# A change to a kernel

A Trainium2 kernel in raw Bass. Each change is traced through the code before it is run; then its result is given, and at the end why.

## The inputs

From the reference program:

~~~python
kernel_name = 'mk_gnn_ffn_d1_gnn_r16_6a6ccc'
~~~

The reference program's inputs, by name, type and shape:

~~~text
x: float32 [3125, 768]
src: int32 [50000]
dst: int32 [50000]
L0_gnn_W0: float32 [768, 768]
L0_gnn_al0: float32 [12, 64]
L0_gnn_ar0: float32 [12, 64]
L0_gnn_b0: float32 [768]
L0_gnn_W1: float32 [768, 768]
L0_gnn_al1: float32 [12, 64]
L0_gnn_ar1: float32 [12, 64]
L0_gnn_b1: float32 [768]
L0_gnn_W2: float32 [768, 768]
L0_gnn_al2: float32 [1, 768]
L0_gnn_ar2: float32 [1, 768]
L0_gnn_b2: float32 [768]
L0_ffn_Wr: float32 [8, 768]
L0_ffn_Wi: float32 [8, 192, 768]
L0_ffn_bi: float32 [8, 192]
L0_ffn_Wo: float32 [8, 768, 192]
L0_ffn_bo: float32 [8, 768]
~~~

## The kernel

This version passes the check below. Parts that the changes do not touch are left out, as marked.

~~~python
from contextlib import ExitStack
import concourse.bass as bass
from concourse import mybir
F32 = mybir.dt.float32
BF16 = mybir.dt.bfloat16
I32 = mybir.dt.int32
U32 = mybir.dt.uint32
ALU = mybir.AluOpType
ACT = mybir.ActivationFunctionType
AX_X = mybir.AxisListType.X
P = 128
N, D = 3125, 768
NE = 50000
NB = -(-N // P)
NPAD = NB * P
LAST = N - (NB - 1) * P
KC = D // P
ET = -(-NE // P)
HEADS = (12, 12, 1)
HMAX = max(HEADS)
G = 5
NBUF = 3
U = G * NBUF
V = -(-(ET + NB - 1) // U) * U
NG = V // G
NI = NG // NBUF
ROW = D + HMAX
HALF = D // 2
EX, FF = 8, 192
F = EX * FF
FC = F // P
NO_NODE = -1.0
SLOPE = 0.2
EPS = 1e-5
class Chain:
    def __init__(self, eng, sem):
        self.eng, self.sem, self.base, self.turns = eng, sem, 0, 0
    def link(self, instruction):
        instruction.then_inc(self.sem, 1)
        self.base += 1
        self.eng.wait_ge(self.sem, self.base + self.turns)
    def enter(self, turn, per):
        self.start, self.per, self.turns = self.base, per, turn * per
    def leave(self, trips):
        assert self.base - self.start == self.per, (self.base - self.start, self.per)
        self.turns, self.base = 0, self.start + trips * self.per
# ... lines 47 to 50 left out
        self.turn = c // 2 if i is None else i + c // 2
        self.reuse = i is not None or c >= 2
        self.rows = LAST if i is None and c == NB - 1 else P
        self.fixed = i is None
    def row0(self):
        return self.n * P
def gnn_ffn(nc, x, src, dst, gnn, ffn, out):
    with ExitStack() as ctx:
        def sb(name, shape, dt=F32):
            return ctx.enter_context(nc.sbuf_tensor(name, shape, dt))
        def sem(name):
            return ctx.enter_context(nc.semaphore(name))
        edges = nc.dram_tensor("edges", (ET, 2 * P), I32, kind="Internal").ap()
        table = [nc.dram_tensor(f"table{l}", (NPAD, D + h), F32, kind="Internal").ap() for l, h in enumerate(HEADS)]
        mixed = [nc.dram_tensor(f"mixed{l}", (NPAD, D), F32, kind="Internal").ap() for l in range(3)]
        PS = ctx.enter_context(nc.psum_tensor("PS", [P, 8, 512], F32))
        arena = sb("arena", [P, U * ROW])
        W = sb("W", [P, 3, KC, D + 2 * HMAX])
        WoT = sb("WoT", [P, FC, D])
# ... lines 70 to 83 left out
        src_k = sb("src_k", [P, V], I32)
        dst_k = sb("dst_k", [P, V])
        b_k = sb("b_k", [1, V + 1], I32)
        odd_k = sb("odd_k", [1, 2, V], I32)
        ends = sb("ends", [1, NB], I32)
        erm = sb("erm", [P, NB, 2 * HMAX])
        ert = sb("ert", [P, NB, HMAX])
        gm = sb("gm", [P, HMAX])
        gmb = sb("gmb", [P, 2, HMAX])
        S = sb("S", [P, NBUF, G, P])
        ST = sb("ST", [P, NBUF, G, P])
        wt = sb("wt", [P, NBUF, G, HMAX])
        wu = sb("wu", [P, NBUF, G, HMAX])
        stage = sb("stage", [P, U], I32)
# ... lines 98 to 103 left out
        def rows_buf(j, q, width=D):
            return arena[:, (2 * j + q) * D:(2 * j + q) * D + width]
        def zr(q, width):
            return arena[:, 12 * D + q * (D + 2 * HMAX):12 * D + q * (D + 2 * HMAX) + width]
        in0, in1, in2, xr, xT, x2 = (lambda q, j=j: rows_buf(j, q) for j in range(6))
        hid = ST[:, :, :, :].rearrange("p a b c -> p (a b c)")
        hg = S[:, :, :, :].rearrange("p a b c -> p (a b c)")
# ... lines 111 to 127 left out
        s_or = sem("s_or"); s_or_st = [sem("s_or_st0"), sem("s_or_st1")]
        s_dve = sem("s_dve"); s_acts = sem("s_acts"); s_pool = sem("s_pool"); s_close = sem("s_close"); s_tick_dve = sem("s_tick_dve")
        AHEAD = U
        def sweep_nodes(eng, begin, end, chain=None, per=0):
            begin(Block(0))
            for c in (0, 1):
                begin(Block(c + 1))
                end(Block(c))
            trips = (NB - 5) // 2
            with eng.Fori(1, 1 + trips) as i:
                if chain:
                    chain.enter(i - 1, per)
                for c in (0, 1):
                    begin(Block(c + 1, i))
                    end(Block(c, i))
            if chain:
                chain.leave(trips)
            for c in (NB - 3, NB - 2):
                begin(Block(c + 1))
                end(Block(c))
            end(Block(NB - 1))
        def free_again(eng, b, sem, l):
            if b.reuse:
                eng.wait_ge(sem, b.n + (NB * l - 1))
        def z_width(l):
            return D + 2 * HEADS[l]
        def flat_banks(b):
            return PS[:, b:b + 2, :].rearrange("p b n -> p (b n)")
        def edge_heads(l, jj):
            w = D + HEADS[l]
            return arena[:, 0:U * w].rearrange("p (u n) -> p u n", u=U)[:, jj * G:(jj + 1) * G, D:w]
        def bk_f():
            return arena[:, 9700:9700 + V]
        def ert_flat(l):
            return ert[:, :, :].rearrange("p b h -> p (b h)")[:, 0:NB * HEADS[l]]
        def wcount():
            return arena[0:125, 400 * 24:401 * 24]
        def tk_row():
            return arena[0:1, U * ROW - V:U * ROW]
        def rows_f():
            return arena[:, 4 * 2 * P:8 * 2 * P]
        def wo_rows(h):
            return arena[:, (4 + 2 * (h % 2)) * D:(6 + 2 * (h % 2)) * D]
        def wr_rows():
            return expert_rows[0:EX, 0:D]
        def bi_rows():
            return expert_rows[0:FC, D:D + P]
        def erm_flat(l):
            return erm[:, :, :].rearrange("p b h -> p (b h)")[:, 0:NB * 2 * HEADS[l]]
        block = ctx.enter_context(nc.Block())
        @block.sync
        def _(sp):
# ... lines 180 to 190 left out
            def load(l):
                last = l == 3
                def begin(b):
                    free_again(sp, b, s_in_used, l)
                    ins = []
                    if l == 0 or last:
                        to = in2 if last else in0
                        ins.append((to(b.q)[0:b.rows], x[bass.ds(b.row0(), b.rows), :]))
                    if l:
                        ins.append((in0(b.q), mixed[l - 1][bass.ds(b.row0(), P), :]))
                        ins.append((in1(b.q), table[l - 1][bass.ds(b.row0(), P), 0:D]))
                    for o, i in ins:
                        sp.dma_start(o, i).then_inc(s_in[b.q], 16)
                return begin
            def store(l):
                def end(b):
                    sp.wait_ge(s_zr, b.n + (NB * l + 1))
                    sp.dma_start(table[l][bass.ds(b.row0(), P), :],
                                 zr(b.q, D + HEADS[l])).then_inc(s_stored[b.q], 16)
                return end
            def store_out(b):
                sp.wait_ge(s_or, b.n + 1)
                sp.dma_start(out[bass.ds(b.row0(), b.rows), :], zr(b.q, D)[0:b.rows]).then_inc(s_or_st[b.q], 16)
            for l in range(4):
                if l == 0:
                    sp.wait_ge(s_waug, 3)
                if l:
                    sp.wait_ge(s_sums_st, 16 * NB * l)
                    sp.dma_start(bias[:, :], gnn[3 * 0 + l - 1]["b"].partition_broadcast(P)).then_inc(s_bias, 16)
                sweep_nodes(sp, load(l), store(l) if l < 3 else store_out)
                if l == 2:
                    sp.wait_ge(s_stored[0], 16 * (NB // 2 + 1) * 3)
                    sp.wait_ge(s_stored[1], 16 * (NB // 2) * 3)
                    for u in range(12):
                        if u >= 2:
# ... lines 226 to 233 left out
                    def sums_out(n, q):
                        sp.wait_ge(s_sums, n + (NB * l + 1))
                        sp.dma_start(mixed[l][bass.ds(n * P, P), :],
                                     sums[:, q, :]).then_inc(s_sums_st, 16)
                        sp.wait_ge(s_sums_st, 16 * n + 16 * (NB * l + 1))
                        sp.sem_inc(s_sums_free, 1)
                    with sp.Fori(0, NB // 2) as i:
                        for c in (0, 1):
                            sums_out(i * 2 + c, (NB * l + c) % 2)
                    sums_out(NB - 1, (NB * l + NB - 1) % 2)
            sp.wait_ge(s_or_st[0], 16 * (NB // 2 + 1))
            sp.wait_ge(s_or_st[1], 16 * (NB // 2))
        @block.gpsimd
        def _(pool):
            pc = Chain(pool, s_pool)
            pc.link(nc.gpsimd.memset(src_k[0:1, 0:P], 0))
            nc.gpsimd.memset(src_k[0:1, P:2 * P], int(NO_NODE)).then_inc(s_const, 3)
            pc.link(nc.gpsimd.memset(ident[:, :], 0.0))
            nc.gpsimd.affine_select(out=ident[:, :], in_=ident[:, :], compare_op=ALU.not_equal, fill=1.0, base=0,
                                    pattern=[[-1, P]], channel_multiplier=1).then_inc(s_const, 1)
            nc.gpsimd.memset(ones[:, :], 1.0).then_inc(s_const, 1)
            nc.gpsimd.memset(zeros[:, :], 0.0).then_inc(s_const, 1)
            nc.gpsimd.memset(zeros_h[:, :], 0.0).then_inc(s_const, 1)
            nc.gpsimd.memset(eps[:, 0:1], EPS).then_inc(s_const, 1)
            nc.gpsimd.memset(eps[:, 1:2], -1.0).then_inc(s_const, 1)
            nc.gpsimd.iota(iota_i[:, :], pattern=[[1, V]], base=0, channel_multiplier=0).then_inc(s_const, 1)
            pc.link(nc.gpsimd.memset(expert_of[:, :], 1.0))
            pc.link(nc.gpsimd.affine_select(out=expert_of[:, :], in_=expert_of[:, :], compare_op=ALU.is_ge, fill=0.0,
                                            base=0, pattern=[[1, F]], channel_multiplier=-FF))
            nc.gpsimd.affine_select(out=expert_of[:, :], in_=expert_of[:, :], compare_op=ALU.is_ge, fill=0.0,
                                    base=FF - 1, pattern=[[-1, F]], channel_multiplier=FF).then_inc(s_const, 1)
            ek = arena[:, 0:4 * 2 * P].bitcast(I32)
            tki = gate[:, 0:4].bitcast(U32)
            pool.wait_ge(s_pad, 16 * 6)
            pool.wait_ge(s_tki, 2)
            pool.sem_inc(s_tick)
            for c in range(4):
                n = min(P, V - c * P)
                nc.gpsimd.indirect_dma_start(ek[0:n, c * 2 * P:(c + 1) * 2 * P], None, edges[:, :],
                                             bass.IndirectOffsetOnAxis(tki[0:n, c:c + 1], 0)).then_inc(s_rows_k, 16)
            for l in range(3):
                pool.wait_ge(s_stored[0], 16 * (NB // 2 + 1) * (l + 1))
                pool.wait_ge(s_stored[1], 16 * (NB // 2) * (l + 1))
                pool.wait_ge(s_tab, NB * (l + 1))
                pool.wait_ge(s_tables, 1)
                if l == 2:
                    pool.wait_ge(s_wT, 24)
                pool.sem_inc(s_tick)
                with pool.Fori(0, NI) as i:
                    for jj in range(NBUF):
                        pool.wait_ge(s_agg, U * i + (G * (jj + 1) + V * l))
                        pool.sem_inc(s_tick)
                        nc.gpsimd.tensor_copy(stage[:, jj * G:(jj + 1) * G],
                                              src_k[:, bass.ds(i * U + jj * G, G)]).then_inc(s_staged, 1)
                        pool.wait_ge(s_staged, NBUF * i + (jj + 1 + NG * l))
                        pool.sem_inc(s_tick)
                        for j in range(jj * G, (jj + 1) * G):
                            w = D + HEADS[l]
                            nc.gpsimd.indirect_dma_start(
                                arena[:, j * w:(j + 1) * w], None, table[l][:, :],
                                bass.IndirectOffsetOnAxis(stage[:, j:j + 1].bitcast(U32), 0)).then_inc(s_z[j], 16)
        @block.scalar
        def _(act):
            ac = Chain(act, s_acts)
            for l in range(3):
                act.dma_start(W[:, l, :, 0:D], gnn[l]["W"].rearrange("(k p) n -> p k n", p=P)).then_inc(s_w[l], 16)
            act.dma_start(bo_sb[:, :], ffn["bo"]).then_inc(s_cload, 16)
            act.dma_start(expert_rows[0:EX, 0:D], ffn["Wr"]).then_inc(s_cload, 16)
            act.dma_start(expert_rows[:, D:D + P], ffn["bi"].rearrange("e f -> (e f)").rearrange("(c p) -> c p", p=P)).then_inc(s_cload, 16)
            albc = [arena[:, (8 + j) * D:(9 + j) * D] for j in range(2)]
            for l in range(3):
# ... lines 305 to 310 left out
            def make_xT(l, banks):
                def xt(b):
                    act.wait_ge(s_xTp, b.n + (NB * l + 1))
                    if l < 3:
                        free_again(act, b, s_zp, l)
                    else:
                        free_again(act, b, s_op, 0)
                    nc.scalar.activation(xT(b.q), banks(b.q)[:, 0:D], ACT.Copy).then_inc(s_xT, 1)
                return xt
            def std(b, k):
                act.wait_ge(s_stat, b.n + (NB * k + 1))
                nc.scalar.activation(stats[:, b.q, 14:15], stats[:, b.q, 13:14], ACT.Sqrt,
                                     bias=eps[:, 0:1]).then_inc(s_std, 1)
            def node_sweep(l):
                xt = make_xT(l, lambda q: flat_banks(2 * q))
                def begin(b):
                    if l == 0:
                        std(b, 0)
                    else:
                        act.wait_ge(s_stat, b.n + (NB * l + 1))
                        ac.link(nc.scalar.activation(in1(b.q), in1(b.q), ACT.Exp))
                        nc.scalar.activation(in1(b.q), in1(b.q), ACT.Identity, bias=eps[:, 1:2]).then_inc(s_std, 1)
                    xt(b)
                def end(b):
                    act.wait_ge(s_zp, b.n + (NB * l + 1))
                    if b.reuse:
                        act.wait_ge(s_stored[b.q], 16 * b.turn + 16 * (NB // 2 + (1 - b.q)) * l)
                    free_again(act, b, s_tab, l)
                    nc.scalar.activation(zr(b.q, z_width(l)), flat_banks(4 + 2 * b.q)[:, 0:z_width(l)],
                                         ACT.Copy).then_inc(s_zr, 1)
                sweep_nodes(act, begin, end, ac if l else None, 2)
            def ffn_weights():
                for u in range(24):
                    if u < 12:
                        at, frm = rows_buf(u % 2, 0), ffn["Wi"].rearrange("e f d -> (e f) d")[u * P:(u + 1) * P, :]
                        to = WiT[:, :, u * P:(u + 1) * P]
                    else:
                        h, half = divmod(u - 12, 2)
                        to = WoT[:, half * 6:half * 6 + 6, h * P:(h + 1) * P]
                    act.wait_ge(s_wT, u + 1)
                    nc.scalar.activation(to, flat_banks(2 * (u % 2))[:, 0:D].rearrange("p (k f) -> p k f", k=6),
                                         ACT.Copy).then_inc(s_wcp, 1)
            def edge_sweep(l):
                H = HEADS[l]
                def copy_ST(g, jj):
                    act.wait_ge(s_STp, g + (NG * l + 1))
                    nc.scalar.activation(ST[:, jj, :, :].rearrange("p g e -> p (g e)"), flat_banks(4)[:, 0:G * P],
                                         ACT.Copy).then_inc(s_ST, 1)
                def body(i, last):
                    for jj in range(NBUF):
                        g = NBUF * i + jj
                        act.wait_ge(s_pre, g + (NG * l + 1))
                        nc.scalar.activation(edge_heads(l, jj), wt[:, jj, :, 0:H], ACT.Exp).then_inc(s_exp, 1)
                        if not (last and jj == NBUF - 1):
                            copy_ST(g + 1, (jj + 1) % NBUF)
                copy_ST(0, 0)
                with act.Fori(0, NI - 1) as i:
                    body(i, False)
                body(NI - 1, True)
# ... lines 370 to 372 left out
                    ffn_weights()
                edge_sweep(l)
            xt = make_xT(3, lambda q: flat_banks(0))
            def begin(b):
                std(b, 3)
                xt(b)
            def end(b):
                for grp in range(3):
                    m = 3 * b.n + grp
                    act.wait_ge(s_hp, m + 1)
                    if b.reuse or b.n or grp >= 2:
                        act.wait_ge(s_hg, m - 1)
                    half = (b.q + grp) % 2
                    for c in range(4):
                        o = nc.scalar.activation(hid[:, half * 512 + c * P:half * 512 + (c + 1) * P],
                                                 PS[:, 2 + half, c * P:(c + 1) * P], ACT.Gelu,
                                                 bias=bi_col[:, 4 * grp + c:4 * grp + c + 1])
                    o.then_inc(s_gelu, 1)
                    if grp == 0:
                        act.wait_ge(s_d, b.n + 1)
                        nc.scalar.activation(gate[:, 1:2], gate[:, 0:1], ACT.Exp).then_inc(s_e, 1)
                        act.wait_ge(s_gTp, b.n + 1)
                        nc.scalar.activation(gT[:, b.q, :], PS[0:EX, 7, P:2 * P], ACT.Copy).then_inc(s_gT, 1)
            sweep_nodes(act, begin, end)
        @block.tensor
        def _(pe):
            pe.sem_inc(s_agg, AHEAD)
# ... lines 400 to 417 left out
            def turn_rows(l, banks):
                def turn(b):
                    pe.wait_ge(s_rows, b.n + (NB * l + 1))
                    if l < 3:
                        free_again(pe, b, s_xT, l)
                    elif b.reuse or b.n:
                        pe.wait_ge(s_xT, b.n + NB * l)
                    for k in range(KC):
                        o = nc.tensor.transpose(banks(b.q)[:, k * P:(k + 1) * P], xr(b.q)[:, k * P:(k + 1) * P],
                                                ident[:, :])
                    o.then_inc(s_xTp, 1)
                return turn
            def node_sweep(l):
                def end(b):
                    pe.wait_ge(s_xT, b.n + (NB * l + 1))
                    free_again(pe, b, s_zr, l)
                    for k in range(KC):
                        lhsT = xT(b.q)[:, k * P:(k + 1) * P]
                        nc.tensor.matmul(PS[:, 4 + 2 * b.q, :], lhsT, W[:, l, k, 0:512], start=(k == 0), stop=(k == KC - 1))
                        o = nc.tensor.matmul(PS[:, 5 + 2 * b.q, 0:z_width(l) - 512], lhsT, W[:, l, k, 512:z_width(l)],
                                             start=(k == 0), stop=(k == KC - 1))
                    o.then_inc(s_zp, 1)
                pe.wait_ge(s_waug, l + 1)
                if l:
                    pe.wait_ge(s_acc_free, 2 + NB * l)
                sweep_nodes(pe, turn_rows(l, lambda q: flat_banks(2 * q)), end)
                H = HEADS[l]
                pe.wait_ge(s_zr, NB * (l + 1))
                pe.wait_ge(s_tab, NB * (l + 1))
                nc.tensor.transpose(PS[0:H, 7, 0:P], gm[:, 0:H], ident[:, :]).then_inc(s_gmT, 1)
                pe.wait_ge(s_diag, l + 1)
                nc.tensor.matmul(PS[:, 7, P:P + H], ones[0:H, :], gmb[0:H, 0, 0:H], start=True, stop=True).then_inc(s_gmB, 1)
            def ffn_weights():
                for u in range(24):
                    if u < 12:
                        frm = lambda k: rows_buf(u % 2, 0)[:, k * P:(k + 1) * P]
                        pe.wait_ge(s_wld[u % 2], 16 * (u // 2 + 1))
                    else:
                        h, half = divmod(u - 12, 2)
                        frm = lambda k: wo_rows(h)[:, (half * 6 + k) * P:(half * 6 + k + 1) * P]
                        if half == 0:
                            pe.wait_ge(s_wol[h % 2], 16 * (h // 2 + 1))
                    if u >= 2:
                        pe.wait_ge(s_wcp, u - 1)
                    for k in range(6):
                        o = nc.tensor.transpose(flat_banks(2 * (u % 2))[:, k * P:(k + 1) * P], frm(k), ident[:, :])
                    o.then_inc(s_wT, 1)
            def edge_sweep(l):
                H = HEADS[l]
                for bank in range(4):
                    nc.tensor.matmul(PS[:, bank, :], zeros_h[:, 0:P], zeros_h[:, :], start=True, stop=True)
                def turn_S(g, jj):
                    pe.wait_ge(s_S, g + (NG * l + 1))
                    for j in range(G):
                        o = nc.tensor.transpose(flat_banks(4)[:, j * P:(j + 1) * P], S[:, jj, j, :], ident[:, :])
                    o.then_inc(s_STp, 1)
                def er_of_edges(g, i, jj):
                    pe.wait_ge(s_ST, g + (NG * l + 1))
                    for j in range(G):
                        b = pe.value_load(b_k[0:1, bass.ds(g * G + j, 1)], min_val=0, max_val=NB - 1)
                        o = nc.tensor.matmul(PS[:, 6, (jj * G + j) * 2 * H:(jj * G + j + 1) * 2 * H], ST[:, jj, j, :],
                                             erm_flat(l)[:, bass.ds(b * (2 * H), 2 * H)], start=True, stop=True)
                    o.then_inc(s_er, 1)
                def add_up(g, jj, j):
                    k = g * G + j
                    w = D + H
                    slot = jj * G + j
                    b = pe.value_load(b_k[0:1, bass.ds(k, 1)], min_val=0, max_val=NB - 1)
                    odd = pe.value_load(odd_k[0:1, l % 2, bass.ds(k, 1)], min_val=0, max_val=1)
                    pe.wait_ge(s_msg, k + (V * l + 1))
                    pe.wait_ge(s_acc_free, b + (NB * l + 1))
                    flat = PS[:, :, :].rearrange("p b n -> p (b n)")
                    nc.tensor.matmul(flat[:, bass.ds(odd * 1024, HALF)], S[:, jj, j, :], arena[:, slot * w:slot * w + HALF],
                                     start=False, stop=True, skip_group_check=True)
                    nc.tensor.matmul(flat[:, bass.ds(odd * 1024 + 512, HALF + H)], S[:, jj, j, :],
                                     arena[:, slot * w + HALF:(slot + 1) * w],
                                     start=False, stop=True, skip_group_check=True).then_inc(s_agg, 1)
                def body(i, last):
                    for jj in range(NBUF):
                        g = NBUF * i + jj
                        if not (last and jj == NBUF - 1):
                            er_of_edges(g + 1, i, (jj + 1) % NBUF)
                        for j in range(G):
                            if j == G - 1 and not (last and jj >= NBUF - 2):
                                turn_S(g + 2, (jj + 2) % NBUF)
                            add_up(g, jj, j)
                pe.wait_ge(s_erm, l + 1)
                turn_S(0, 0)
                er_of_edges(0, 0, 0)
                turn_S(1, 1)
                with pe.Fori(0, NI - 1) as i:
                    body(i, False)
                body(NI - 1, True)
            for l in range(3):
                node_sweep(l)
                if l == 2:
# ... lines 514 to 519 left out
            for k in range(KC):
                nc.tensor.transpose(PS[:, 2, k * EX:(k + 1) * EX], wr_rows()[:, k * P:(k + 1) * P], ident[0:EX, 0:EX])
            nc.tensor.transpose(PS[:, 3, 0:FC], bi_rows(), ident[0:FC, 0:FC]).then_inc(s_wT, 1)
            pe.wait_ge(s_wcp, 26)
            def end(b):
                pe.wait_ge(s_xT, b.n + (NB * 3 + 1))
                if b.reuse or b.n:
                    pe.wait_ge(s_g, b.n)
                for k in range(KC):
                    o = nc.tensor.matmul(PS[:, 7, 0:EX], xT(b.q)[:, k * P:(k + 1) * P], WrT[:, k * EX:(k + 1) * EX],
                                         start=(k == 0), stop=(k == KC - 1))
                o.then_inc(s_lg, 1)
                def up(grp):
                    m = 3 * b.n + grp
                    if b.reuse or b.n or grp >= 2:
                        pe.wait_ge(s_gelu, m - 1)
                    for c in range(4):
                        for k in range(KC):
                            f = (4 * grp + c) * P
                            o = nc.tensor.matmul(PS[:, 2 + (b.q + grp) % 2, c * P:(c + 1) * P], WiT[:, k, f:f + P],
                                                 xT(b.q)[:, k * P:(k + 1) * P], start=(k == 0), stop=(k == KC - 1))
                    o.then_inc(s_hp, 1)
                def spread(grp):
                    if b.reuse or b.n or grp:
                        pe.wait_ge(s_hg, 3 * b.n + grp)
                    for c in range(4):
                        f = (4 * grp + c) * P
                        o = nc.tensor.matmul(PS[:, 4, c * P:(c + 1) * P], expert_of[:, f:f + P], gT[:, b.q, :],
                                             start=True, stop=True)
                    o.then_inc(s_gx, 1)
                def down(grp):
                    pe.wait_ge(s_hg, 3 * b.n + grp + 1)
                    for c in range(4 * grp, 4 * grp + 4):
                        nc.tensor.matmul(PS[:, 5, :], hg[:, c * P:(c + 1) * P], WoT[:, c, 0:512], start=(c == 0), stop=False)
                        o = nc.tensor.matmul(PS[:, 6, 0:D - 512], hg[:, c * P:(c + 1) * P], WoT[:, c, 512:D],
                                             start=(c == 0), stop=False)
                    return o
                up(0)
                pe.wait_ge(s_g, b.n + 1)
                nc.tensor.transpose(PS[0:EX, 7, P:2 * P], gate[:, 32:32 + EX], ident[:, :]).then_inc(s_gTp, 1)
                up(1)
                pe.wait_ge(s_gT, b.n + 1)
                spread(0)
                up(2)
                spread(1)
                if b.reuse or b.n:
                    pe.wait_ge(s_or, b.n)
                down(0)
                spread(2)
                down(1)
                down(2)
                nc.tensor.matmul(PS[:, 5, :], gT[:, b.q, :], bo_sb[:, 0:512], start=False, stop=True)
                nc.tensor.matmul(PS[:, 6, 0:D - 512], gT[:, b.q, :], bo_sb[:, 512:D], start=False, stop=True).then_inc(s_op, 1)
            sweep_nodes(pe, turn, end)
        @block.vector
        def _(dve):
            dc = Chain(dve, s_dve)
# ... lines 577 to 606 left out
            link(nc.vector.tensor_tensor(tk_row(), iota_f[0:1, :], bk_f()[0:1, :], ALU.subtract))
            nc.vector.tensor_scalar(tk_row(), tk_row(), float(ET - 1), None, ALU.min).then_inc(s_prep, 1)
            link(nc.vector.tensor_copy(b_k[0:1, 0:V], bk_f()[0:1, :]))
            link(nc.vector.memset(b_k[0:1, V:V + 1], NB))
            link(nc.vector.tensor_scalar(odd_k[0:1, 0, :], b_k[0:1, 0:V], 1, None, ALU.bitwise_and))
            link(nc.vector.tensor_scalar(odd_k[0:1, 1, :], odd_k[0:1, 0, :], 1, None, ALU.bitwise_xor))
            link(nc.vector.tensor_copy(ends[0:1, 0:NB - 1], enter[0:1, :]))
            link(nc.vector.memset(ends[0:1, NB - 1:NB], V))
            dve.wait_ge(s_tk, 1)
            nc.vector.tensor_copy(gate[:, 0:3].bitcast(U32), PS[:, 1, 0:3]).then_inc(s_tki, 1)
            nc.vector.tensor_copy(gate[0:V - 3 * P, 3:4].bitcast(U32), PS[0:V - 3 * P, 1, 3:4]).then_inc(s_tki, 1)
            dve.wait_ge(s_rows_k, 16 * 4)
            nc.vector.tensor_copy(rows_f(), arena[:, 0:4 * 2 * P].bitcast(I32)).then_inc(s_rows_f, 1)
            dve.wait_ge(s_turned, 1)
            link(nc.vector.tensor_copy(src_k[:, :], PS[:, 2, 0:V]))
# ... lines 622 to 626 left out
            for l in range(3):
                H = HEADS[l]
# ... lines 629 to 643 left out
            def layernorm(b, rows, k, used):
                st = stats[:, b.q, :]
                nc.vector.bn_stats(st[:, 0:6], rows[:, 0:HALF])
                link(nc.vector.bn_stats(st[:, 6:12], rows[:, HALF:D]))
                dve.sem_inc(s_tick_dve)
                nc.vector.bn_aggr(st[:, 12:14], st[:, 0:12]).then_inc(s_stat, 1)
                dve.wait_ge(s_std, b.n + (NB * k + 1))
                link(nc.vector.reciprocal(st[:, 15:16], st[:, 14:15]))
                o = nc.vector.tensor_scalar(xr(b.q), rows, st[:, 12:13], st[:, 15:16], ALU.subtract, ALU.mult)
                return o
            def node_sweep(l):
                H = HEADS[l]
                def begin(b):
                    in_ready(b, l)
                    free_again(dve, b, s_xTp, l)
                    if l == 0:
                        link(layernorm(b, in0(b.q), 0, None))
                    else:
                        u, m = in0(b.q), in1(b.q)
                        link(nc.vector.tensor_tensor(u, u, m, ALU.add))
                        link(nc.vector.tensor_tensor(u, u, bias[:, :], ALU.add))
                        nc.vector.tensor_scalar(m, u, 0.0, None, ALU.min).then_inc(s_stat, 1)
                        dve.wait_ge(s_std, b.n + (NB * l + 1))
                        link(nc.vector.scalar_tensor_tensor(out=xr(b.q), in0=u, scalar=0.0, in1=m,
                                                            op0=ALU.max, op1=ALU.add))
                    dve.sem_inc(s_rows, 1)
                    dve.sem_inc(s_in_used, 1)
                def end(b):
                    dve.wait_ge(s_zr, b.n + (NB * l + 1))
                    nc.vector.tensor_copy(ert_flat(l)[:, bass.ds(b.n * H, H)], zr(b.q, D + 2 * H)[:, D + H:D + 2 * H])
                    link(nc.vector.tensor_tensor(gm[0:b.rows, 0:H], gm[0:b.rows, 0:H], zr(b.q, D + H)[0:b.rows, D:D + H],
                                                 ALU.max))
                    dve.sem_inc(s_tab, 1)
                link(nc.vector.memset(gm[:, :], -3.0e38))
                if l:
                    dve.wait_ge(s_bias, 16 * l)
                sweep_nodes(dve, begin, end, dc, 2 * ((3 if l == 0 else 3) + 1))
                dve.wait_ge(s_gmT, l + 1)
                link(nc.vector.tensor_reduce(gmb[0:H, 1, 0:1], PS[0:H, 7, 0:P], AX_X, ALU.max))
                nc.vector.tensor_scalar(gmb[0:H, 0, 0:H], ident[0:H, 0:H], gmb[0:H, 1, 0:1], None,
                                        ALU.mult).then_inc(s_diag, 1)
                dve.wait_ge(s_gmB, l + 1)
                e3 = erm_flat(l).rearrange("p (b h) -> p b h", b=NB)
                ert3 = ert_flat(l).rearrange("p (b h) -> p b h", b=NB)
                link(nc.vector.tensor_copy(e3[:, :, 0:H], ert3))
                link(nc.vector.tensor_tensor(ert3, ert3, PS[:, 7, P:P + H].unsqueeze(1).broadcast_to([P, NB, H]), ALU.add))
                nc.vector.scalar_tensor_tensor(out=e3[:, :, H:2 * H], in0=ert3, scalar=SLOPE, in1=ert3,
                                               op0=ALU.mult, op1=ALU.max).then_inc(s_erm, 1)
            def edge_sweep(l):
                H = HEADS[l]
# ... lines 694 to 749 left out
                def body(i, last):
                    for jj in range(NBUF):
                        g = NBUF * i + jj
                        exponents(g, i, jj)
                        if not (last and jj == NBUF - 1):
                            one_hots(g + 1, (jj + 1) % NBUF)
                        weigh(g, jj)
                        if jj or not isinstance(i, int) or i:
                            close_blocks(g - 1)
# ... lines 759 to 772 left out
            def begin(b):
                in_ready(b, 3)
                free_again(dve, b, s_xTp, 3)
                free_again(dve, b, s_or, 0)
                u = in0(b.q)
                link(nc.vector.tensor_tensor(u, u, in1(b.q), ALU.add))
                link(nc.vector.tensor_tensor(u, u, bias[:, :], ALU.add))
                link(nc.vector.tensor_tensor(x2(b.q), u, in2(b.q), ALU.add))
                link(layernorm(b, x2(b.q), 3, None))
                dve.sem_inc(s_rows, 1)
                dve.sem_inc(s_in_used, 1)
            def end(b):
                dve.wait_ge(s_lg, b.n + 1)
                if b.reuse or b.n:
                    dve.wait_ge(s_gTp, b.n)
                lg, top = gate[:, 8:16], gate[:, 16:24]
                link(nc.vector.tensor_copy(lg, PS[:, 7, 0:EX]))
                dve.sem_inc(s_tick_dve)
                link(nc.vector.max(top, lg))
                dve.sem_inc(s_tick_dve)
                link(nc.vector.max_index(gate_i[:, :], top, lg))
                nc.vector.tensor_tensor(gate[:, 0:1], top[:, 1:2], top[:, 0:1], ALU.subtract).then_inc(s_d, 1)
                link(nc.vector.tensor_copy(gate[:, 24:32], gate_i[:, :]))
                dve.wait_ge(s_e, b.n + 1)
                link(nc.vector.tensor_scalar(gate[:, 2:3], gate[:, 1:2], 1.0, None, ALU.add))
                link(nc.vector.reciprocal(gate[:, 3:4], gate[:, 2:3]))
                link(nc.vector.tensor_tensor(gate[:, 4:5], gate[:, 1:2], gate[:, 3:4], ALU.mult))
                link(nc.vector.tensor_scalar(gate[:, 40:48], iota_row[:, 0:EX], gate[:, 24:25], gate[:, 3:4],
                                             ALU.is_equal, ALU.mult))
                link(nc.vector.tensor_scalar(gate[:, 48:56], iota_row[:, 0:EX], gate[:, 25:26], gate[:, 4:5],
                                             ALU.is_equal, ALU.mult))
                link(nc.vector.tensor_tensor(gate[:, 32:40], gate[:, 40:48], gate[:, 48:56], ALU.add))
                dve.sem_inc(s_g, 1)
                for grp in range(3):
                    m = 3 * b.n + grp
                    dve.wait_ge(s_gelu, m + 1)
                    dve.wait_ge(s_gx, m + 1)
                    if grp == 0 and (b.reuse or b.n):
                        dve.wait_ge(s_op, b.n)
                    half = (b.q + grp) % 2
                    nc.vector.tensor_tensor(hg[:, grp * 512:(grp + 1) * 512], hid[:, half * 512:(half + 1) * 512],
                                            PS[:, 4, :], ALU.mult).then_inc(s_hg, 1)
                dve.wait_ge(s_op, b.n + 1)
                if b.reuse:
                    dve.wait_ge(s_or_st[b.q], 16 * b.turn)
                nc.vector.tensor_tensor(zr(b.q, D), x2(b.q), flat_banks(5)[:, 0:D], ALU.add).then_inc(s_or, 1)
            dve.wait_ge(s_bias, 16 * 3)
            sweep_nodes(dve, begin, end, dc, 2 * (3 + 3 + 10))
_INS = ["x", "src", "dst"] + [f"L0_gnn_{n}{i}" for i in range(3) for n in ("W", "al", "ar", "b")] + [
    f"L0_ffn_{n}" for n in ("Wr", "Wi", "bi", "Wo", "bo")]
def kernel(**inputs):
    import numpy as _np
    import concourse.bacc as _bacc
    from concourse.bass_utils import run_bass_kernel_spmd as _run
    nc = _bacc.Bacc("TRN2", target_bir_lowering=False, num_devices=1)
    arrays, args = {}, {}
    for name in _INS:
        a = _np.ascontiguousarray(inputs[name])
        arrays[f"in_{name}"] = a
        args[name] = nc.dram_tensor(f"in_{name}", a.shape, mybir.dt.from_np(a.dtype), kind="ExternalInput").ap()
    out = nc.dram_tensor("out_0", (N, D), F32, kind="ExternalOutput").ap()
    gnn = [{n: args[f"L0_gnn_{n}{i}"] for n in ("W", "al", "ar", "b")} for i in range(3)]
    ffn = {n: args[f"L0_ffn_{n}"] for n in ("Wr", "Wi", "bi", "Wo", "bo")}
    gnn_ffn(nc, args["x"], args["src"], args["dst"], gnn, ffn, out)
    r = _run(nc, [arrays], core_ids=[0])
    return r.results[0]["out_0"]
~~~

## The check

Each version is built for the chip and then run in the instruction-level simulator with its race detector on. The run must end, and the outputs must be finite and agree with the reference within bounds. A version can fail by a data race, a semaphore race, a deadlock, NaN or inf, wrong values, a read of memory that it has not written, or a refusal by the build. The simulator fills memory that was never written with NaN and refuses most reads of bytes that still belong to an earlier tile.

## Change 1, to the kernel above

~~~diff
--- before.py
+++ after.py
@@ -84,7 +84,7 @@
         src_k = sb("src_k", [P, V], I32)
         dst_k = sb("dst_k", [P, V])
         b_k = sb("b_k", [1, V + 1], I32)
-        odd_k = sb("odd_k", [1, 2, V], I32)
+        b_g = sb("b_g", [1, NG, 12], I32)
         ends = sb("ends", [1, NB], I32)
         erm = sb("erm", [P, NB, 2 * HMAX])
         ert = sb("ert", [P, NB, HMAX])
@@ -128,24 +128,21 @@
         s_or = sem("s_or"); s_or_st = [sem("s_or_st0"), sem("s_or_st1")]
         s_dve = sem("s_dve"); s_acts = sem("s_acts"); s_pool = sem("s_pool"); s_close = sem("s_close"); s_tick_dve = sem("s_tick_dve")
         AHEAD = U
-        def sweep_nodes(eng, begin, end, chain=None, per=0):
-            begin(Block(0))
-            for c in (0, 1):
-                begin(Block(c + 1))
-                end(Block(c))
+        def sweep_nodes(eng, stages, chain=None, per=0):
+            def steps(i, ts):
+                for t in ts:
+                    for stage, lead in stages:
+                        if i is not None or 0 <= t + lead < NB:
+                            stage(Block(t + lead, i))
+            steps(None, range(-max(lead for _, lead in stages), 2))
             trips = (NB - 5) // 2
             with eng.Fori(1, 1 + trips) as i:
                 if chain:
                     chain.enter(i - 1, per)
-                for c in (0, 1):
-                    begin(Block(c + 1, i))
-                    end(Block(c, i))
+                steps(i, (0, 1))
             if chain:
                 chain.leave(trips)
-            for c in (NB - 3, NB - 2):
-                begin(Block(c + 1))
-                end(Block(c))
-            end(Block(NB - 1))
+            steps(None, range(NB - 3, NB))
         def free_again(eng, b, sem, l):
             if b.reuse:
                 eng.wait_ge(sem, b.n + (NB * l - 1))
@@ -202,22 +199,13 @@
                     for o, i in ins:
                         sp.dma_start(o, i).then_inc(s_in[b.q], 16)
                 return begin
-            def store(l):
-                def end(b):
-                    sp.wait_ge(s_zr, b.n + (NB * l + 1))
-                    sp.dma_start(table[l][bass.ds(b.row0(), P), :],
-                                 zr(b.q, D + HEADS[l])).then_inc(s_stored[b.q], 16)
-                return end
-            def store_out(b):
-                sp.wait_ge(s_or, b.n + 1)
-                sp.dma_start(out[bass.ds(b.row0(), b.rows), :], zr(b.q, D)[0:b.rows]).then_inc(s_or_st[b.q], 16)
             for l in range(4):
                 if l == 0:
                     sp.wait_ge(s_waug, 3)
                 if l:
                     sp.wait_ge(s_sums_st, 16 * NB * l)
                     sp.dma_start(bias[:, :], gnn[3 * 0 + l - 1]["b"].partition_broadcast(P)).then_inc(s_bias, 16)
-                sweep_nodes(sp, load(l), store(l) if l < 3 else store_out)
+                sweep_nodes(sp, [(load(l), 0)])
                 if l == 2:
                     sp.wait_ge(s_stored[0], 16 * (NB // 2 + 1) * 3)
                     sp.wait_ge(s_stored[1], 16 * (NB // 2) * 3)
@@ -241,8 +229,6 @@
                         for c in (0, 1):
                             sums_out(i * 2 + c, (NB * l + c) % 2)
                     sums_out(NB - 1, (NB * l + NB - 1) % 2)
-            sp.wait_ge(s_or_st[0], 16 * (NB // 2 + 1))
-            sp.wait_ge(s_or_st[1], 16 * (NB // 2))
         @block.gpsimd
         def _(pool):
             pc = Chain(pool, s_pool)
@@ -271,7 +257,19 @@
                 n = min(P, V - c * P)
                 nc.gpsimd.indirect_dma_start(ek[0:n, c * 2 * P:(c + 1) * 2 * P], None, edges[:, :],
                                              bass.IndirectOffsetOnAxis(tki[0:n, c:c + 1], 0)).then_inc(s_rows_k, 16)
+            def store(l):
+                def run(b):
+                    pool.wait_ge(s_zr, b.n + (NB * l + 1))
+                    pool.sem_inc(s_tick)
+                    nc.gpsimd.dma_start(table[l][bass.ds(b.row0(), P), :],
+                                        zr(b.q, D + HEADS[l])).then_inc(s_stored[b.q], 16)
+                return run
+            def store_out(b):
+                pool.wait_ge(s_or, b.n + 1)
+                pool.sem_inc(s_tick)
+                nc.gpsimd.dma_start(out[bass.ds(b.row0(), b.rows), :], zr(b.q, D)[0:b.rows]).then_inc(s_or_st[b.q], 16)
             for l in range(3):
+                sweep_nodes(pool, [(store(l), 0)])
                 pool.wait_ge(s_stored[0], 16 * (NB // 2 + 1) * (l + 1))
                 pool.wait_ge(s_stored[1], 16 * (NB // 2) * (l + 1))
                 pool.wait_ge(s_tab, NB * (l + 1))
@@ -292,6 +290,9 @@
                             nc.gpsimd.indirect_dma_start(
                                 arena[:, j * w:(j + 1) * w], None, table[l][:, :],
                                 bass.IndirectOffsetOnAxis(stage[:, j:j + 1].bitcast(U32), 0)).then_inc(s_z[j], 16)
+            sweep_nodes(pool, [(store_out, 0)])
+            pool.wait_ge(s_or_st[0], 16 * (NB // 2 + 1))
+            pool.wait_ge(s_or_st[1], 16 * (NB // 2))
         @block.scalar
         def _(act):
             ac = Chain(act, s_acts)
@@ -323,22 +324,21 @@
                                      bias=eps[:, 0:1]).then_inc(s_std, 1)
             def node_sweep(l):
                 xt = make_xT(l, lambda q: flat_banks(2 * q))
-                def begin(b):
+                def finish_rows(b):
                     if l == 0:
                         std(b, 0)
                     else:
                         act.wait_ge(s_stat, b.n + (NB * l + 1))
                         ac.link(nc.scalar.activation(in1(b.q), in1(b.q), ACT.Exp))
                         nc.scalar.activation(in1(b.q), in1(b.q), ACT.Identity, bias=eps[:, 1:2]).then_inc(s_std, 1)
-                    xt(b)
-                def end(b):
+                def copy_z(b):
                     act.wait_ge(s_zp, b.n + (NB * l + 1))
                     if b.reuse:
                         act.wait_ge(s_stored[b.q], 16 * b.turn + 16 * (NB // 2 + (1 - b.q)) * l)
                     free_again(act, b, s_tab, l)
                     nc.scalar.activation(zr(b.q, z_width(l)), flat_banks(4 + 2 * b.q)[:, 0:z_width(l)],
                                          ACT.Copy).then_inc(s_zr, 1)
-                sweep_nodes(act, begin, end, ac if l else None, 2)
+                sweep_nodes(act, [(finish_rows, 2), (xt, 1), (copy_z, 0)], ac if l else None, 2)
             def ffn_weights():
                 for u in range(24):
                     if u < 12:
@@ -373,10 +373,7 @@
                     ffn_weights()
                 edge_sweep(l)
             xt = make_xT(3, lambda q: flat_banks(0))
-            def begin(b):
-                std(b, 3)
-                xt(b)
-            def end(b):
+            def hidden(b):
                 for grp in range(3):
                     m = 3 * b.n + grp
                     act.wait_ge(s_hp, m + 1)
@@ -393,7 +390,7 @@
                         nc.scalar.activation(gate[:, 1:2], gate[:, 0:1], ACT.Exp).then_inc(s_e, 1)
                         act.wait_ge(s_gTp, b.n + 1)
                         nc.scalar.activation(gT[:, b.q, :], PS[0:EX, 7, P:2 * P], ACT.Copy).then_inc(s_gT, 1)
-            sweep_nodes(act, begin, end)
+            sweep_nodes(act, [(hidden, 0), (lambda b: std(b, 3), 1), (xt, 1)])
         @block.tensor
         def _(pe):
             pe.sem_inc(s_agg, AHEAD)
@@ -428,19 +425,23 @@
                     o.then_inc(s_xTp, 1)
                 return turn
             def node_sweep(l):
-                def end(b):
-                    pe.wait_ge(s_xT, b.n + (NB * l + 1))
-                    free_again(pe, b, s_zr, l)
-                    for k in range(KC):
+                def product(b, ks):
+                    for k in ks:
                         lhsT = xT(b.q)[:, k * P:(k + 1) * P]
                         nc.tensor.matmul(PS[:, 4 + 2 * b.q, :], lhsT, W[:, l, k, 0:512], start=(k == 0), stop=(k == KC - 1))
                         o = nc.tensor.matmul(PS[:, 5 + 2 * b.q, 0:z_width(l) - 512], lhsT, W[:, l, k, 512:z_width(l)],
                                              start=(k == 0), stop=(k == KC - 1))
-                    o.then_inc(s_zp, 1)
+                    return o
+                def first_half(b):
+                    pe.wait_ge(s_xT, b.n + (NB * l + 1))
+                    free_again(pe, b, s_zr, l)
+                    product(b, range(KC // 2))
+                def second_half(b):
+                    product(b, range(KC // 2, KC)).then_inc(s_zp, 1)
                 pe.wait_ge(s_waug, l + 1)
                 if l:
                     pe.wait_ge(s_acc_free, 2 + NB * l)
-                sweep_nodes(pe, turn_rows(l, lambda q: flat_banks(2 * q)), end)
+                sweep_nodes(pe, [(first_half, 0), (turn_rows(l, lambda q: flat_banks(2 * q)), 1), (second_half, 0)])
                 H = HEADS[l]
                 pe.wait_ge(s_zr, NB * (l + 1))
                 pe.wait_ge(s_tab, NB * (l + 1))
@@ -471,19 +472,21 @@
                     for j in range(G):
                         o = nc.tensor.transpose(flat_banks(4)[:, j * P:(j + 1) * P], S[:, jj, j, :], ident[:, :])
                     o.then_inc(s_STp, 1)
-                def er_of_edges(g, i, jj):
+                def blocks_of(g):
+                    return nc.values_load_multi_w_load_instructions(
+                        b_g[0:1, bass.ds(g, 1), 0:G].rearrange("o g j -> o (g j)"), engines=[mybir.EngineType.PE],
+                        min_val=0, max_val=NB - 1)[1]
+                def er_of_edges(g, jj, blocks):
                     pe.wait_ge(s_ST, g + (NG * l + 1))
-                    for j in range(G):
-                        b = pe.value_load(b_k[0:1, bass.ds(g * G + j, 1)], min_val=0, max_val=NB - 1)
+                    for j, b in enumerate(blocks):
                         o = nc.tensor.matmul(PS[:, 6, (jj * G + j) * 2 * H:(jj * G + j + 1) * 2 * H], ST[:, jj, j, :],
                                              erm_flat(l)[:, bass.ds(b * (2 * H), 2 * H)], start=True, stop=True)
                     o.then_inc(s_er, 1)
-                def add_up(g, jj, j):
+                def add_up(g, jj, j, b):
                     k = g * G + j
                     w = D + H
                     slot = jj * G + j
-                    b = pe.value_load(b_k[0:1, bass.ds(k, 1)], min_val=0, max_val=NB - 1)
-                    odd = pe.value_load(odd_k[0:1, l % 2, bass.ds(k, 1)], min_val=0, max_val=1)
+                    odd = (b + l) % 2
                     pe.wait_ge(s_msg, k + (V * l + 1))
                     pe.wait_ge(s_acc_free, b + (NB * l + 1))
                     flat = PS[:, :, :].rearrange("p b n -> p (b n)")
@@ -495,19 +498,14 @@
                 def body(i, last):
                     for jj in range(NBUF):
                         g = NBUF * i + jj
-                        if not (last and jj == NBUF - 1):
-                            er_of_edges(g + 1, i, (jj + 1) % NBUF)
+                        blocks = blocks_of(g)
                         for j in range(G):
                             if j == G - 1 and not (last and jj >= NBUF - 2):
                                 turn_S(g + 2, (jj + 2) % NBUF)
-                            add_up(g, jj, j)
+                            add_up(g, jj, j, blocks[j])
+                        if not (last and jj == NBUF - 1):
+                            er_of_edges(g + 1, (jj + 1) % NBUF)
                 pe.wait_ge(s_erm, l + 1)
-                turn_S(0, 0)
-                er_of_edges(0, 0, 0)
-                turn_S(1, 1)
-                with pe.Fori(0, NI - 1) as i:
-                    body(i, False)
-                body(NI - 1, True)
             for l in range(3):
                 node_sweep(l)
                 if l == 2:
@@ -521,7 +519,7 @@
                 nc.tensor.transpose(PS[:, 2, k * EX:(k + 1) * EX], wr_rows()[:, k * P:(k + 1) * P], ident[0:EX, 0:EX])
             nc.tensor.transpose(PS[:, 3, 0:FC], bi_rows(), ident[0:FC, 0:FC]).then_inc(s_wT, 1)
             pe.wait_ge(s_wcp, 26)
-            def end(b):
+            def experts(b):
                 pe.wait_ge(s_xT, b.n + (NB * 3 + 1))
                 if b.reuse or b.n:
                     pe.wait_ge(s_g, b.n)
@@ -547,13 +545,6 @@
                         o = nc.tensor.matmul(PS[:, 4, c * P:(c + 1) * P], expert_of[:, f:f + P], gT[:, b.q, :],
                                              start=True, stop=True)
                     o.then_inc(s_gx, 1)
-                def down(grp):
-                    pe.wait_ge(s_hg, 3 * b.n + grp + 1)
-                    for c in range(4 * grp, 4 * grp + 4):
-                        nc.tensor.matmul(PS[:, 5, :], hg[:, c * P:(c + 1) * P], WoT[:, c, 0:512], start=(c == 0), stop=False)
-                        o = nc.tensor.matmul(PS[:, 6, 0:D - 512], hg[:, c * P:(c + 1) * P], WoT[:, c, 512:D],
-                                             start=(c == 0), stop=False)
-                    return o
                 up(0)
                 pe.wait_ge(s_g, b.n + 1)
                 nc.tensor.transpose(PS[0:EX, 7, P:2 * P], gate[:, 32:32 + EX], ident[:, :]).then_inc(s_gTp, 1)
@@ -564,13 +555,20 @@
                 spread(1)
                 if b.reuse or b.n:
                     pe.wait_ge(s_or, b.n)
-                down(0)
+                down(b, 0)
                 spread(2)
-                down(1)
-                down(2)
+                down(b, 1)
+            def down(b, grp):
+                pe.wait_ge(s_hg, 3 * b.n + grp + 1)
+                for c in range(4 * grp, 4 * grp + 4):
+                    nc.tensor.matmul(PS[:, 5, :], hg[:, c * P:(c + 1) * P], WoT[:, c, 0:512], start=(c == 0), stop=False)
+                    nc.tensor.matmul(PS[:, 6, 0:D - 512], hg[:, c * P:(c + 1) * P], WoT[:, c, 512:D],
+                                     start=(c == 0), stop=False)
+            def rest(b):
+                down(b, 2)
                 nc.tensor.matmul(PS[:, 5, :], gT[:, b.q, :], bo_sb[:, 0:512], start=False, stop=True)
                 nc.tensor.matmul(PS[:, 6, 0:D - 512], gT[:, b.q, :], bo_sb[:, 512:D], start=False, stop=True).then_inc(s_op, 1)
-            sweep_nodes(pe, turn, end)
+            sweep_nodes(pe, [(experts, 0), (turn, 1), (rest, 0)])
         @block.vector
         def _(dve):
             dc = Chain(dve, s_dve)
@@ -608,8 +606,11 @@
             nc.vector.tensor_scalar(tk_row(), tk_row(), float(ET - 1), None, ALU.min).then_inc(s_prep, 1)
             link(nc.vector.tensor_copy(b_k[0:1, 0:V], bk_f()[0:1, :]))
             link(nc.vector.memset(b_k[0:1, V:V + 1], NB))
-            link(nc.vector.tensor_scalar(odd_k[0:1, 0, :], b_k[0:1, 0:V], 1, None, ALU.bitwise_and))
-            link(nc.vector.tensor_scalar(odd_k[0:1, 1, :], odd_k[0:1, 0, :], 1, None, ALU.bitwise_xor))
+            starts = b_k[0:1, 0:V].rearrange("o (g j) -> o g j", j=G)
+            link(nc.vector.tensor_copy(b_g[0:1, :, 0:G], starts))
+            link(nc.vector.tensor_copy(b_g[0:1, :, 8:9], starts[:, :, 0:1]))
+            link(nc.vector.tensor_copy(b_g[0:1, 0:NG - 1, 9:10], starts[:, 1:NG, 0:1]))
+            link(nc.vector.memset(b_g[0:1, NG - 1:NG, 9:10], NB))
             link(nc.vector.tensor_copy(ends[0:1, 0:NB - 1], enter[0:1, :]))
             link(nc.vector.memset(ends[0:1, NB - 1:NB], V))
             dve.wait_ge(s_tk, 1)
@@ -677,7 +678,7 @@
                 link(nc.vector.memset(gm[:, :], -3.0e38))
                 if l:
                     dve.wait_ge(s_bias, 16 * l)
-                sweep_nodes(dve, begin, end, dc, 2 * ((3 if l == 0 else 3) + 1))
+                sweep_nodes(dve, [(begin, 2), (end, 0)], dc, 2 * (3 + 1))
                 dve.wait_ge(s_gmT, l + 1)
                 link(nc.vector.tensor_reduce(gmb[0:H, 1, 0:1], PS[0:H, 7, 0:P], AX_X, ALU.max))
                 nc.vector.tensor_scalar(gmb[0:H, 0, 0:H], ident[0:H, 0:H], gmb[0:H, 1, 0:1], None,
@@ -781,7 +782,7 @@
                 link(layernorm(b, x2(b.q), 3, None))
                 dve.sem_inc(s_rows, 1)
                 dve.sem_inc(s_in_used, 1)
-            def end(b):
+            def gates(b):
                 dve.wait_ge(s_lg, b.n + 1)
                 if b.reuse or b.n:
                     dve.wait_ge(s_gTp, b.n)
@@ -812,12 +813,13 @@
                     half = (b.q + grp) % 2
                     nc.vector.tensor_tensor(hg[:, grp * 512:(grp + 1) * 512], hid[:, half * 512:(half + 1) * 512],
                                             PS[:, 4, :], ALU.mult).then_inc(s_hg, 1)
+            def result(b):
                 dve.wait_ge(s_op, b.n + 1)
                 if b.reuse:
                     dve.wait_ge(s_or_st[b.q], 16 * b.turn)
                 nc.vector.tensor_tensor(zr(b.q, D), x2(b.q), flat_banks(5)[:, 0:D], ALU.add).then_inc(s_or, 1)
             dve.wait_ge(s_bias, 16 * 3)
-            sweep_nodes(dve, begin, end, dc, 2 * (3 + 3 + 10))
+            sweep_nodes(dve, [(gates, 0), (begin, 1), (result, 0)], dc, 2 * (3 + 3 + 10))
 _INS = ["x", "src", "dst"] + [f"L0_gnn_{n}{i}" for i in range(3) for n in ("W", "al", "ar", "b")] + [
     f"L0_ffn_{n}" for n in ("Wr", "Wi", "bi", "Wo", "bo")]
 def kernel(**inputs):
~~~

### Trace

1. The hunks, in order.
 - `odd_k` [1, 2, V] I32 becomes `b_g` [1, NG, 12] I32 in SBUF.
 - `sweep_nodes` takes a list of (stage, lead) pairs.
 - SP loses `store`, `store_out` and the final `s_or_st` waits; its sweep is `[(load(l), 0)]`.
 - GpSimd gains `store`, `store_out`, one sweep per layer and a last one, plus the `s_or_st` waits.
 - ACT node sweep: `finish_rows` 2, `xt` 1, `copy_z` 0. ACT FFN: `hidden`, then `std` and `xt`.
 - PE node sweep: the product is split in halves around the transpose (banks 4 to 7, `s_zp`, `s_xTp`).
 - PE edge sweep: `blocks_of`, new `er_of_edges` and `add_up` signatures, a changed `body`; the lines after `pe.wait_ge(s_erm, l + 1)` go.
 - PE FFN: `experts`, `turn`, `rest`; `down` takes `b`.
 - DVE: fills `b_g`; node sweep `begin` 2, `end` 0; FFN `gates`, `begin`, `result`.

2. Space and filling of `b_g`. ET = 391, NB = 25, U = 15, so V = 420, NG = 84, NI = 28. `odd_k` took 2*420*4 = 3360 B and `b_g` takes 84*12*4 = 4032 B: 672 B more per partition. The total cannot be formed. DVE writes columns 0 to 4 from `starts`, 8 from `starts[:, :, 0:1]`, and 9 of rows 0 to 82 and then row 83. Columns 5 to 7, 10 and 11 stay unwritten; the only printed reader, `blocks_of`, takes `0:G`. Each write follows `link(nc.vector.tensor_copy(b_k[0:1, 0:V], ...))`, whose wait closes the read of `b_k`.

3. Do the sweep indices still cover blocks 0 to 24 once? trips = 10, i = 1 to 10. Lead 0: the prologue has t = 0, 1; the loop has t = 2i, 2i+1, hence 2 to 21; the epilogue has 22 to 24. Lead 2: the prologue t = -2..1 gives blocks 0 to 3, the loop 4 to 23, and the epilogue 24 by the bound `t + lead < NB`. Lead 1 gives 0 to 2, 3 to 22, 23 and 24. Block 24 always has i None, so LAST rows apply. `Block.__init__` is partly left out; `self.turn = c // 2 if i is None else i + c // 2` holds for c = 3. Coverage is complete.

4. Chain counts. DVE layer 0: `layernorm` has two links and the caller's link makes three, plus one in `end`: 4 per block, 8 per trip, as passed. ACT: one link per block in `finish_rows`, 2 per trip. DVE FFN: `begin` 6, `gates` 10, giving 32. The assertion in `leave` holds.

5. Does the node sweep of layer 0 stop or race with the new leads? DVE: begin(0), begin(1), begin(2), end(0). begin(2) overwrites xr(0) and waits `s_xTp` >= 1, met by PE turn(0) at t = -1. ACT: std(0); std(1), xt(0); std(2), xt(1), copy_z(0). std(2) needs `s_stat` 3 from begin(2), which needs turn(0), and turn(0) needs `s_rows` 1. PE at t = 0: first_half(0) waits `s_xT` 1, turn(1) waits `s_rows` 2, second_half(0) raises `s_zp` to 1. copy_z(0) waits `s_zp` 1. No ring forms.
 At t = 1, xt(2) overwrites nothing, and it is xt(2) that refills xT(0): its wait is `s_zp` >= 1, signalled by second_half(0). A middle block, n = 10: turn(10) waits `s_xT` 9, so block 8's copy has left banks 0 and 1.

6. Can `turn` between the halves spoil the accumulation? turn(b+1) writes banks 0 to 3; the product of block b accumulates in 4/5 or 6/7. The Trainium skill (PSUM) states that a first matmul clears bits in its own 2 KiB bank only, so the open groups keep their sums.

7. Stores on GpSimd. store(0) waits `s_zr` 1, then reads zr(0). copy_z(2) waits `s_stored[0]` >= 16*1, so the second DMA on that semaphore is issued only after the first has finished; b = 24 has turn 12 and waits 192 after twelve stores. The gathers that overwrite the arena wait `s_stored[0]` 208, `s_stored[1]` 192 and `s_tab` 25. That covers all reads of zr by DMA and by DVE. Is GpSimd stuck before this sweep? It has only issued its row gathers by then, after `s_pad` and `s_tki`, which the preparation feeds. DRAM tables are read only past the same `s_stored` totals.

8. Now the PE edge sweep. After the change the function runs the zeroing matmuls over banks 0 to 3, defines `turn_S`, `blocks_of`, `er_of_edges`, `add_up` and `body`, executes `pe.wait_ge(s_erm, l + 1)`, and then the next line is `for l in range(3):` of the block. The removed lines are `turn_S(0, 0)`, `er_of_edges(0, 0, 0)`, `turn_S(1, 1)`, the `pe.Fori(0, NI - 1)` and `body(NI - 1, True)`. Is anything put back elsewhere? No added line calls `turn_S` or `body`; `body` is named only in its own definition on PE. So no edge matmul or transpose is emitted in any layer.

9. Which waits lose their increments? `s_STp` is raised only by `turn_S`; `s_er` only by `er_of_edges`; `s_agg` by `add_up` and once by `pe.sem_inc(s_agg, AHEAD)`, that is to 15.
 - ACT, layer 0: `copy_ST(0, 0)` waits `s_STp` >= 0 + 0 + 1 = 1. It stays 0, so ACT stops there.
 - GpSimd: i = 0 waits `s_agg` 5, 10, 15, all met. i = 1, jj = 0 waits 15*1 + 5 = 20 against 15, so it stops.
 - SP: the first `sums_out` waits `s_sums` >= 1, whose source is in the omitted DVE closing lines.
 - PE: node_sweep(1) waits `s_acc_free` >= 27, and then needs `s_xT` 26 from ACT, which is stuck at `copy_ST`.
 None of these depends on schedule, and no other printed line increments `s_STp`.

10. Could something fail earlier? The order of the preparation is unchanged apart from `b_g`. `odd_k` may have further uses in the omitted DVE lines; the printed code shows none after the diff. `blocks_of` and PE's `(b + l) % 2` are never traced, so the builder does not judge them. The zeroing matmuls on banks 0 to 3 come after `pe.wait_ge(s_zr, NB * (l + 1))`; `s_zr` 25 follows every ACT transpose copy in ACT's order, closing the bank reads.

11. FFN sweep, briefly. PE: turn(0) at t = -1, then experts(0), turn(1), rest(0). DVE: begin(0), gates(0), begin(1), result(0). ACT: std and xt of 0, then hidden(0), then std and xt of 1. hidden(0) needs `s_hp`, `s_hg`, `s_d` and `s_gTp`, all from experts(0) and gates(0). `down(b, 2)` in rest(0) follows turn(1), whose rows come from begin(1), issued after gates(0). No ring appears, though execution does not get this far.

12. Weighing. The node sweeps, stores and counters close. The missing edge work on PE leaves ACT at `s_STp` >= 1 in layer 0 on every schedule, with GpSimd and PE held behind it. The forecast is that the run never ends: a deadlock in the first edge sweep.

Verdict before the run: it deadlocks (chance of passing: 2 in 100).

### Result

The version deadlocked.

~~~text
DeadlockException: Deadlock detected!
simulate(): machine quiescent with 6 timeline(s) still parked — deadlock:
  The program has branches, so an instruction said to be still to come may never run.
  Core 0: PL is stuck at I-543 (EventSemaphore, just before kernel.py:284): s_agg (Sem166) is 15 and must be >= 20. Everything found on this core that adds to it has run; PE I-1683 (EventSemaphore) is the last in program order.
  Core 0: DVE is stuck at I-3868 (EventSemaphore, just before kernel.py:708): s_er (Sem162) is 0 and must be >= 1. Nothing found on this core adds to it.
  Core 0: ACT is stuck at I-1077 (Activation, kernel.py:357): s_STp (Sem160) is 0 and must be >= 1. Nothing found on this core adds to it.
  Core 0: PE is stuck at I-1883 (EventSemaphore, just before kernel.py:423): s_acc_free (Sem167) is 2 and must be >= 27. DVE I-4000 (TensorCopy, kernel.py:749) would add 1, but comes 52 instructions after I-3868, where DVE is stuck; 26 more instructions would add to it.
  Core 0: SP is stuck at I-8353 (FusedRegOps, just before kernel.py:224): s_sums (Sem168) is 0 and must be >= 1. DVE I-3982 (TensorTensor, kernel.py:741) would add 1, but comes 49 instructions after I-3868, where DVE is stuck; 26 more instructions would add to it.
~~~

## Trying a fix

Steps 8 and 9 found it: the removed driver leaves ACT's s_STp and DVE's s_er at 0. The same PE body omits er_of_edges' third argument and places turn_S(g + 2) before er_of_edges(g + 1), likely a ring through DVE's exponents and one_hots; both are mended.

~~~diff
--- before.py
+++ after.py
@@ -499,4 +499,6 @@
                     for jj in range(NBUF):
                         g = NBUF * i + jj
+                        if not (last and jj == NBUF - 1):
+                            er_of_edges(g + 1, (jj + 1) % NBUF, blocks_of(g + 1))
                         blocks = blocks_of(g)
                         for j in range(G):
@@ -504,7 +506,11 @@
                                 turn_S(g + 2, (jj + 2) % NBUF)
                             add_up(g, jj, j, blocks[j])
-                        if not (last and jj == NBUF - 1):
-                            er_of_edges(g + 1, (jj + 1) % NBUF)
                 pe.wait_ge(s_erm, l + 1)
+                turn_S(0, 0)
+                er_of_edges(0, 0, blocks_of(0))
+                turn_S(1, 1)
+                with pe.Fori(0, NI - 1) as i:
+                    body(i, False)
+                body(NI - 1, True)
             for l in range(3):
                 node_sweep(l)
~~~

PE again turns 84 groups, feeds er for 84 and raises s_agg 420 times per layer, in the order of the passing kernel. blocks_of and PE's (b + l) % 2 are traced for the first time, so a refused access pattern, too few registers or a lost bound on odd could stop the build. Later sweeps run for the first time too. The index g + 1 stays at most 83, and the parity agrees with odd_k, so a pass is likelier than not. Chance of passing: 77 in 100.

The patched version passed the check.

The run confirms that the restored driver lets every layer finish with right outputs; the patched version was not run on a chip. The patch cures the fault. Moving `er_of_edges` ahead of the `add_up` calls was not tested alone, and its "likely a ring" guesses at the left-out `exponents` and `one_hots`. It gives up the change's later place for that call and reads every group's blocks twice; a place just before `turn_S(g + 2, ...)`, which was not run, would avoid the same suspected ring.

## Why change 1 failed

The rule that decides the case comes from the code and the message: a wait whose only increments are never issued never ends, whatever the schedule. Before the change, `turn_S(0, 0)`, `er_of_edges(0, 0, 0)`, `turn_S(1, 1)`, the `pe.Fori` loop and the last `body` issued those increments in each layer. A chip would hang too (not run); the Trainium skill's page on debugging hangs lists unsatisfiable waits as a cause.

The trace in hindsight. The forecast was right, by the right cause; steps 8 and 9 decided it.

Step 5 says "xt(2) overwrites nothing"; it overwrites block 0's `xT(0)`, as the same sentence then admits. Step 12 says "GpSimd and PE held behind it": GpSimd lacks `s_agg`, which only the uncalled `add_up` would raise above 15, and the message holds PE through DVE's wait for `s_er`. Step 9 names `s_er` as lost but does not list DVE among the parked engines.

Step 10 notes that `blocks_of` and PE's `(b + l) % 2` are never traced, but no step notices that the call of `er_of_edges` in `body` lacks its third argument. Restoring the driver alone would have failed the build: the old `er_of_edges(0, 0, 0)` would pass 0 as `blocks` to `enumerate`, and with that mended the call in `body` would still lack its argument.

PE reaching layer 1's `s_acc_free` wait shows that layer 0's node sweep ended. The FFN order of step 11 was not reached in the failing run; the patched version ran it to the end. SP's source for `s_sums` rested on left-out lines; the message names DVE I-3982.

To carry over. When a change rewrites helper functions of one engine's sweep, check that the calls which drive them still exist and pass the arguments that the new signatures ask for, and for each semaphore they increment, compare its remaining total with the highest count that any engine waits for.
